# A change to a kernel

A Trainium2 kernel in raw Bass. Each change is traced through the code before it is run; then its result is given, and at the end why.

## The inputs

From the reference program:

~~~python
kernel_name = 'mk_flamingo_gated_d2_seqx_r8_b441f3'
~~~

The reference program's inputs, by name, type and shape:

~~~text
x: float32 [64, 128, 128]
ctx_1024: float32 [64, 77, 128]
mask_Bx1xSxS2_if1: int32 [64, 1, 128, 77]
mask_BxS2_ff1: float32 [64, 77]
g_xattn: float32 [2]
g_ffn: float32 [2]
L0_xattn_Wv: float32 [128, 128]
L0_xattn_Wk: float32 [128, 128]
L0_xattn_Wq: float32 [128, 128]
L0_xattn_Wo: float32 [128, 128]
L0_xattn_bo: float32 [128]
L0_ffn_router_w: float32 [128, 8]
L0_ffn_up_w: float32 [8, 128, 512]
L0_ffn_down_w: float32 [8, 512, 128]
L1_xattn_Wq: float32 [128, 128]
L1_xattn_bq: float32 [128]
L1_xattn_Wk: float32 [128, 128]
L1_xattn_bk: float32 [128]
L1_xattn_Wv: float32 [128, 128]
L1_xattn_bv: float32 [128]
L1_xattn_Wo: float32 [128, 128]
L1_xattn_bo: float32 [128]
L1_ffn_rw1: float32 [128, 512]
L1_ffn_rb1: float32 [512]
L1_ffn_rw2: float32 [512, 8]
L1_ffn_rb2: float32 [8]
L1_ffn_W1: float32 [8, 128, 512]
L1_ffn_b1: float32 [8, 512]
L1_ffn_W2: float32 [8, 512, 128]
L1_ffn_b2: float32 [8, 128]
~~~

## The kernel

This version passes the check below. Parts that the changes do not touch are left out, as marked.

~~~python
from contextlib import ExitStack
import numpy as np
import concourse.bass as bass
from concourse import mybir
F32 = mybir.dt.float32
F16 = mybir.dt.float16
BF16 = mybir.dt.bfloat16
I32 = mybir.dt.int32
ALU = mybir.AluOpType
ACT = mybir.ActivationFunctionType
AX = mybir.AxisListType.X
B, S, D = 64, 128, 128
K2 = 77
H, HD = 16, 8
G = 4
E, HID = 8, 512
C = HID // 128
TB = 4
# ... lines 19 to 24 stand in the diff
EPS = 1e-5
BQ, BK, BV, BO1, BO0, B2, RB2 = 0, 512, 1024, 1152, 1280, 1408, 1408 + E * D
NBIAS = RB2 + E
C_ID, C_NQ, C_NK, C_SEL, C_UP, C_LOW, C_HALF, C_EPS = 0, 128, 129, 130, 133, 197, 261, 265
NCONST = C_EPS + TB
def wait(eng, sem, value):
    if isinstance(value, int) and value <= 0:
        return
    eng.wait_ge(sem, value)
def loaded(i, p):
    return 8 * (i - p) + 16
def flamingo(nc, x, ctx_in, mask0, mask1, gates_in, consts, wq, wk, wv, wo, biases, rw0, up, down, rw1, rw2, b1, rb1, out):
    with ExitStack() as ctx:
        def sb(name, shape, dt):
            return ctx.enter_context(nc.sbuf_tensor(name, shape, dt))
        def sem(name):
            return ctx.enter_context(nc.semaphore(name))
        made = {}
        def shared_sem(name):
            if name not in made:
                made[name] = sem(name)
            return made[name]
        x_all = sb("x_all", [128, B, D], F32)
        cst = sb("cst", [128, NCONST], F32)
        ident_bf = sb("ident_bf", [128, 128], BF16)
        ones_all = sb("ones_all", [128, 128], BF16)
        ones_bf = ones_all[0:3, :]
        tg = sb("tg", [128, 4], F32)
# ... lines 53 to 56 left out
        bias_bf = sb("bias_bf", [3, NBIAS], BF16)
# ... lines 58 to 64 left out
        rw0_hl = sb("rw0_hl", [128, 2, E], F16)
        rw1_hl = sb("rw1_hl", [128, 2, HID], F16)
        rw2_hl = sb("rw2_hl", [128, 2, C, E], F16)
# ... lines 68 to 73 left out
        xn = sb("xn", [128, 2, D], F32)
# ... lines 75 to 79 left out
        v_s = sb("v_s", [K2, 2, H, 32], F32)
        mx = sb("mx", [128, H], F32)
        sd = sb("sd", [128, 4, G, K2], F32)
        NP, NPT = H * K2, H * 128
        shared = sb("shared", [128, max(NP + NPT, 2 * C * TOK)], F32)
        p_s = shared[:, 0:NP].rearrange("q (j g k) -> q j g k", j=4, g=G)
        pt_s = shared[0:K2, NP:NP + NPT].rearrange("k (j g q) -> k j g q", j=4, g=G)
# ... lines 87 to 93 stand in the diff
        h32 = sb("h32", [128, C, TOK], F32)
        h_hl = shared[:, 0:2 * C * TOK].bitcast(F16).rearrange("p (a t c n) -> p a t c n", a=2, t=2, c=C)
        lg = sb("lg", [128, TB, E], F32)
        cmp_a = sb("cmp_a", [128, TB, E, E], F32)
        cmp_b = sb("cmp_b", [128, TB, E, E], F32)
        rank = sb("rank", [128, TB, E], F32)
        lmax = sb("lmax", [128, TB], F32)
        lsum = sb("lsum", [128, TB], F32)
        gate = sb("gate", [128, B, E], F32)
        ps_s = ctx.enter_context(nc.psum_tensor("ps_s", [128, 4, 512], F32))
        ps_a = ctx.enter_context(nc.psum_tensor("ps_a", [128, 512], F32))
        ps_b = ctx.enter_context(nc.psum_tensor("ps_b", [128, 512], F32))
        ps_6 = ctx.enter_context(nc.psum_tensor("ps_6", [128, 512], F32))
        ps_7 = ctx.enter_context(nc.psum_tensor("ps_7", [128, 512], F32))
        ident = cst[:, C_ID:C_ID + 128]
# ... lines 109 to 112 left out
        progs = {k: [] for k in ("sp", "act", "dve", "pool", "pe")}
        def setup_sp(sp):
            sp.dma_start(cst[:, :], consts).then_inc(m["setup_ld"], 16)
            sp.dma_start(tg[:, :], gates_in.partition_broadcast(128)).then_inc(m["setup_ld"], 16)
# ... lines 117 to 130 left out
        rb1_f = small_w[:, o:o + C]
# ... lines 132 to 149 left out
        def setup_dve(dve):
# ... lines 151 to 157 left out
            nc.vector.tensor_scalar(wq_s[:, :, :, :], wq_s[:, :, :, :], float(INV), None, ALU.mult).then_inc(m["const_ok"], 1)
# ... lines 159 to 180 left out
            sp.wait_ge(m["const_ok"], NCONST_OK)
            for k in range(3):
                sp.dma_start(pen1[k:k + 1, :, :], pen_parts[:, k, :]).then_inc(m["pen_moved"], 16)
        def attention(layer):
            o = layer * B
            n = ("x_ld0", "x_ld1", "ctx_ld0", "ctx_ld1", "mask_ld0", "mask_ld1", "pen", "st1", "st2", "st3", "st4", "xn", "xct", "xct_ev", "q", "q_hi", "q_st",
                 "kv", "v_ev", "k_hi", "k_st", "s", "mx", "sd", "p", "pt0", "pt1", "pt2", "pt3", "pe0", "pe1", "pe2", "pe3",
# ... lines 188 to 195 stand in the diff
                    sp.dma_start(x_all[:, bass.ds(i - o, 1), :], x[bass.ds(i - o, 1), :, :].rearrange("b s d -> s b d")).then_inc(s[f"x_ld{p}"], 16)
                wait(sp, s["xct"], xct_of(i - 2))
                sp.dma_start(ctx_s[:, p, :], ctx_in[bass.ds(i - o, 1), :, :].rearrange("b s d -> s (b d)")).then_inc(s[f"ctx_ld{p}"], 16)
                if layer == 0:
                    wait(sp, s["pen"], i - 1)
                    sp.dma_start(mask_s[:, p, :], mask0[bass.ds(i - o, 1), 0, :, :].rearrange("b s k -> s (b k)")).then_inc(s[f"mask_ld{p}"], 16)
            def sp_prog(sp):
# ... lines 203 to 209 stand in the diff
                    pen_sp(sp)
                with sp.Fori(o + 2, o + B - 1, 2) as i:
                    load(sp, i, 0)
                    load(sp, i + 1, 1)
            def pool_batch(pool, i, p):
                if layer == 0:
                    wait(pool, s[f"mask_ld{p}"], loaded(i, p))
                    wait(pool, s["s"], i - 1)
                wait(pool, s["st2"], i + 1)
                nc.gpsimd.tensor_tensor(rstd[:, p, :], mv[:, p, 1:2], cst[:, C_EPS:C_EPS + 1], ALU.add).then_inc(s["st3"], 1)
                if layer == 0:
# ... lines 221 to 234 stand in the diff
                pe.wait_ge(s[f"ctx_ld{p}"], loaded(i, p))
                nc.tensor.transpose(ps_7[:, 128:256], xn[:, p, :], ident)
                return nc.tensor.transpose(ps_7[:, 256:256 + K2], ctx_s[:, p, :], ident[0:K2, 0:K2])
            def prob_transposes(j, sem_):
                ps = (ps_a, ps_b)[j % 2]
# ... lines 240 to 249 stand in the diff
                        o_ = ps_6[:, g * 128:(g + 1) * 128]
                        mm = nc.tensor.matmul(o_, wq_s[:, layer, g, :], xc_t[:, p, 128:256], start=True, stop=layer == 0)
                        if layer:
                            mm = nc.tensor.matmul(o_, bias_bf[:, BQ + g * 128:BQ + (g + 1) * 128], ones_bf[:, :], start=False, stop=True)
                    mm.then_inc(s["q"], 1)
                if tail:
                    pe.wait_ge(s["pe2"], t + 1)
                    pe.wait_ge(s["pe3"], t + 1)
                    for g in range(G):
                        for j in range(4):
# ... lines 260 to 266 stand in the diff
                        nc.tensor.matmul(o_, wk_s[:, layer, g, :], xc_t[:, p, 256:256 + K2], start=True, stop=layer == 0)
                        if layer:
                            nc.tensor.matmul(o_, bias_bf[:, BK + g * 128:BK + (g + 1) * 128], ones_bf[:, 0:K2], start=False, stop=True)
                    o_ = ps_6[0:K2, G * K2:G * K2 + 128]
                    mm = nc.tensor.matmul(o_, xc_t[:, p, 256:256 + K2], wv_s[:, layer, :], start=True, stop=layer == 0)
                    if layer:
                        mm = nc.tensor.matmul(o_, ones_bf[:, 0:K2], bias_bf[:, BV:BV + 128], start=False, stop=True)
                    mm.then_inc(s["kv"], 1)
                if tail:
                    pe.wait_ge(s["u_ev"], t + 1)
                    wait(pe, s["x_new"], t)
                    for g in range(G):
                        mm = nc.tensor.transpose(ps_7[:, g * 128:(g + 1) * 128], u_s[:, g, :], ident)
                    mm.then_inc(s["ut"], 1)
                if mid:
                    pe.wait_ge(s["p"], k + 1)
# ... lines 283 to 298 stand in the diff
                    wait(pe, s["sd"], i)
                    for j in range(4):
                        o_ = ps_s[:, j, 0:G * K2].rearrange("q (g k) -> q g k", g=G)
                        if layer == 0:
                            nc.tensor.matmul(o_, ident_bf[:, :], pen0[:, p:p + 1, :].broadcast_to([128, G, K2]), start=True, stop=True)
                        else:
                            nc.tensor.matmul(o_, ones_all[:, :], pen1[:, bass.ds(i - o, 1), :].broadcast_to([128, G, K2]), start=True, stop=True)
                    for g in range(G):
                        for j in range(4):
                            r = 32 * j
                            mm = nc.tensor.matmul(ps_s[:, j, g * K2:(g + 1) * K2], q_st[r:r + 32, g, :], k_st[r:r + 32, g, :],
                                                  start=False, stop=True, skip_group_check=True)
                    mm.then_inc(s["s"], 1)
                if tail:
                    pe.wait_ge(s["xct_ev"], xct_of(i + 1))
                    nc.tensor.matmul(ps_7[:, 0:128], xc_t[:, q, 0:128], wo_s[:, layer, :], start=True, stop=False)
                    bo = BO1 if layer else BO0
                    nc.tensor.matmul(ps_7[:, 0:128], ones_bf[:, :], bias_bf[:, bo:bo + 128], start=False, stop=True).then_inc(s["o"], 1)
                if mid:
# ... lines 318 to 333 stand in the diff
                    pe.wait_ge(m["const_ok"], NCONST_OK)
# ... lines 335 to 368 stand in the diff
                    nc.scalar.activation(pt_s[:, j, :, :].rearrange("k g q -> k (g q)"), ps[0:K2, :], ACT.Copy).then_inc(s[f"pe{j}"], 1)
# ... lines 370 to 388 stand in the diff
                if layer == 0:
                    wait(dve, s[f"x_ld{p}"], loaded(i, p))
                wait(dve, s["xn"], i - 1)
                nc.vector.bn_stats(stats[:, p, :], xb).then_inc(s["st1"], 1)
            def norm_aggregate(p):
                nc.vector.bn_aggr(mv[:, p, :], stats[:, p, :]).then_inc(s["st2"], 1)
            def normalise(dve, i, p, n):
                wait(dve, s["st1"], n)
                wait(dve, s["st4"], i + 1)
# ... lines 398 to 420 stand in the diff
                    nc.vector.reciprocal(rden[:, :], ut[:, :, HD]).then_inc(s["rden"], 1)
# ... lines 422 to 453 stand in the diff
            progs["pe"].append(pe_prog)
            progs["act"].append(act_prog)
# ... lines 456 to 592 stand in the diff
        def experts(layer):
            o = layer * NBLK
            n = ("w_ld", "w_hi", "w_lo", "up", "h_ev", "h_hi", "h_lo", "y", "x_new")
            s = {k: shared_sem("f_" + k) for k in n}
            ups = [shared_sem(f"f_up{c}") for c in range(C)]
# ... lines 598 to 607 stand in the diff
            def split_weights(act, dve):
                for k, dst in enumerate((up_hl[:, :, :, :], down_hl[:, :, :, :, :].rearrange("p t e c d -> p t e (c d)"))):
                    if act is not None:
                        act.wait_ge(s["w_ld"], 16 * (2 * layer + k + 1))
                        nc.scalar.activation(dst[:, 0], stage[:, :, :], ACT.Copy).then_inc(s["w_hi"], 1)
                    else:
                        dve.wait_ge(s["w_hi"], 2 * layer + k + 1)
                        nc.vector.tensor_tensor(dst[:, 1], stage[:, :, :], dst[:, 0], ALU.subtract).then_inc(s["w_lo"], 1)
            def pe_prog(pe):
                pe.wait_ge(m["phase_end"], base)
                pe.wait_ge(s["w_lo"], 2 * layer + 2)
                def up_products(i, e, u):
                    for c in range(C):
                        wait(pe, evs[c], u)
                        for k, (a, w) in enumerate(((0, 0), (1, 0), (0, 1))):
                            mm = nc.tensor.matmul(ps_s[:, c, :], up_hl[:, w, e, c * 128:(c + 1) * 128],
                                                  xt_hl[:, a, bass.ds((i - o) * TOK, TOK)], start=k == 0, stop=k == 2)
                        mm.then_inc(ups[c], 1)
                def down_products(e, u):
                    ps = (ps_a, ps_b)[e % 2]
                    pe.wait_ge(los[C - 1], u + 1)
                    wait(pe, s["x_new"], u - 1)
# ... lines 630 to 658 left out
            def act_prog(act):
                act.wait_ge(m["phase_end"], base)
                split_weights(act, None)
                with act.Fori(o, o + NBLK) as i:
                    for e in range(E):
                        u = i * E + e
                        for c in range(C):
                            act.wait_ge(ups[c], u + 1)
                            act.wait_ge(los[c], u)
                            if layer:
                                nc.scalar.activation(h32[:, c, :], ps_s[:, c, :], ACT.Relu, bias=b1_f[:, e, c:c + 1]).then_inc(evs[c], 1)
                            else:
                                nc.scalar.activation(h32[:, c, :], ps_s[:, c, :], ACT.Gelu_apprx_tanh).then_inc(evs[c], 1)
                phase_end(act)
            def pool_prog(pool):
                pool.wait_ge(m["phase_end"], base)
                phase_end(pool)
            def dve_prog(dve):
                dve.wait_ge(m["phase_end"], base)
                split_weights(None, dve)
                def hidden(e, u):
                    for c in range(C):
                        dve.wait_ge(evs[c], u + 1)
                        if c == 0:
                            wait(dve, s["y"], u - 1)
                        nc.vector.tensor_copy(h_hl[:, e % 2, 0, c, :], h32[:, c, :]).then_inc(his[c], 1)
                        dve.wait_ge(his[c], u + 1)
                        nc.vector.tensor_tensor(h_hl[:, e % 2, 1, c, :], h32[:, c, :], h_hl[:, e % 2, 0, c, :], ALU.subtract).then_inc(los[c], 1)
                def residual(i, e, u):
                    ps = (ps_a, ps_b)[e % 2]
                    dve.wait_ge(s["y"], u + 1)
                    wait(dve, s["x_new"], u)
                    for b in range(TB):
                        xb = x_all[:, bass.ds((i - o) * TB + b, 1), :].rearrange("s b d -> s (b d)")
                        gb = gate[:, bass.ds((i - o) * TB + b, 1), e:e + 1].rearrange("s b e -> s (b e)")
                        ins = nc.vector.scalar_tensor_tensor(xb, ps[:, b * 128:(b + 1) * 128], gb, xb, ALU.mult, ALU.add)
                    ins.then_inc(s["x_new"], 1)
                hidden(0, o * E)
                for e in range(E):
                    hidden((e + 1) % 2, o * E + e + 1)
                    residual(o, e, o * E + e)
                with dve.Fori(o + 1, o + NBLK - 1) as i:
                    for e in range(E):
                        hidden((e + 1) % 2, i * E + e + 1)
                        residual(i, e, i * E + e)
                i = o + NBLK - 1
                for e in range(E):
                    if e < E - 1:
                        hidden((e + 1) % 2, i * E + e + 1)
                    residual(i, e, i * E + e)
                phase_end(dve)
            progs["sp"].append(sp_prog)
            progs["pool"].append(pool_prog)
            progs["pe"].append(pe_prog)
            progs["act"].append(act_prog)
# ... lines 714 to 723 stand in the diff
        @block.sync
        def _(sp):
            for f in progs["sp"]:
                f(sp)
            store(sp)
        @block.gpsimd
# ... lines 730 to 756 left out
        both = [stack(a[f"L{l}_xattn_{name}"], G).T.reshape(D, G, 128) for l in range(2)]
# ... lines 758 to 760 left out
    bias = np.concatenate([
        stack(a["L1_xattn_bq"], 0), stack(a["L1_xattn_bk"], 0), a["L1_xattn_bv"], a["L1_xattn_bo"], a["L0_xattn_bo"],
        a["L1_ffn_b2"].reshape(-1), a["L1_ffn_rb2"]])
# ... lines 764 to 792 left out
~~~

## The check

Each version is built for the chip and then run in the instruction-level simulator with its race detector on. The run must end, and the outputs must be finite and agree with the reference within bounds. A version can fail by a data race, a semaphore race, a deadlock, NaN or inf, wrong values, a read of memory that it has not written, or a refusal by the build. The simulator fills memory that was never written with NaN and refuses most reads of bytes that still belong to an earlier tile.

## Change 1, to the kernel above

~~~diff
--- before.py
+++ after.py
@@ -19,6 +19,7 @@
 NBLK = B // TB
 TOK = TB * S
 TOPK = (4, 2)
+FREE = 320
 INV = 1.0 / np.sqrt(np.float32(HD))
 PEN0 = float(-1e20 * INV)
 FMIN = float(np.finfo(np.float32).min)
@@ -87,7 +88,8 @@
         u_s = sb("u_s", [128, G, 128], F32)
         rden = sb("rden", [128, H], F32)
         an = sb("an", [128, H, HD], F32)
-        xn4 = sb("xn4", [128, 2, TB, D], F32)
+        xn4 = sb("xn4", [128, TB, D], F32)
+        hr_hl = sb("hr_hl", [128, 2, C, 128], F16)
         wide = sb("wide", [128, B * S], F32)
         xt_hl = wide[:, :].bitcast(F16).rearrange("p (a n) -> p a n", a=2)
         bias_f = wide[0:3, 0:3 * NBIAS].rearrange("p (a n) -> p a n", a=3)
@@ -188,8 +190,27 @@
                  "u", "u_ev", "ut", "rden", "an", "o", "x_new")
             s = {k: shared_sem("a_" + k) for k in n}
             neg_q, neg_k = cst[:, C_NQ:C_NQ + 1], cst[:, C_NK:C_NK + 1]
+            CHAIN = 3 if layer else 1
+            rn = ("st", "st2", "st3", "st4", "xn", "xt", "hi", "lo", "hid", "h_ev", "h_hi", "h_lo", "l", "lg", "lmax", "sub", "exp",
+                  "cmp", "cmq", "cms", "rank", "sel", "prod", "sum", "rec", "gate")
+            z = {k: shared_sem("r_" + k) for k in rn}
+            OR = layer * NBLK
             def xct_of(i):
                 return i + 1 + 3 * layer
+            def on(i):
+                return not isinstance(i, int) or o <= i < o + B
+            def block_on(r):
+                return not isinstance(r, int) or OR <= r < OR + NBLK
+            def steps(eng, f):
+                for r in (0, 1):
+                    for b in range(TB):
+                        f(eng, OR + r, b)
+                with eng.Fori(OR + 2, OR + NBLK - 1) as r:
+                    for b in range(TB):
+                        f(eng, r, b)
+                for r in (NBLK - 1, NBLK, NBLK + 1):
+                    for b in range(TB):
+                        f(eng, OR + r, b)
             def load(sp, i, p):
                 if layer == 0:
                     wait(sp, s["st1"], i - 1)
@@ -203,7 +224,7 @@
                 if layer == 0:
                     setup_sp(sp)
                 else:
-                    sp.wait_ge(m["phase_end"], 3 * 4)
+                    sp.wait_ge(m["phase_end"], 2 * 4)
                 load(sp, o, 0)
                 load(sp, o + 1, 1)
                 if layer == 0:
@@ -221,14 +242,22 @@
                     nc.gpsimd.tensor_scalar(pen0[:, p, :], mask_s[:, p, :], 0, PEN0, ALU.is_equal, ALU.mult).then_inc(s["pen"], 1)
                 wait(pool, s["st3"], i + 1)
                 nc.gpsimd.tensor_tensor(rstd[:, p, :], rstd[:, p, :], cst[:, C_HALF:C_HALF + 1], ALU.pow).then_inc(s["st4"], 1)
+            def pool_step(pool, r, b):
+                i = r * TB + b
+                if b == 2 and block_on(r - 1):
+                    R = r - 1
+                    pool.wait_ge(z["st2"], R + 1)
+                    nc.gpsimd.tensor_tensor(rs4[:, :, 0], mv4[:, :, 1], cst[:, C_EPS:C_EPS + TB], ALU.add).then_inc(z["st3"], 1)
+                    pool.wait_ge(z["st3"], R + 1)
+                    nc.gpsimd.tensor_tensor(rs4[:, :, 0], rs4[:, :, 0], cst[:, C_HALF:C_HALF + TB], ALU.pow).then_inc(z["st4"], 1)
+                if on(i + 2):
+                    pool_batch(pool, i + 2, b % 2)
             def pool_prog(pool):
                 if layer == 0:
                     setup_pool(pool)
                 pool_batch(pool, o, 0)
                 pool_batch(pool, o + 1, 1)
-                with pool.Fori(o + 2, o + B - 1, 2) as i:
-                    pool_batch(pool, i, 0)
-                    pool_batch(pool, i + 1, 1)
+                steps(pool, pool_step)
                 phase_end(pool)
             def next_transposes(pe, i, p):
                 pe.wait_ge(s["xn"], i + 1)
@@ -240,10 +269,44 @@
                 for g in range(G):
                     mm = nc.tensor.transpose(ps[0:K2, g * 128:(g + 1) * 128], p_s[:, j, g, :], ident)
                 mm.then_inc(sem_, 1)
-            def front(pe, i, p, mid, tail):
+            def token_transposes(pe, R):
+                pe.wait_ge(z["xn"], R + 1)
+                if layer:
+                    wait(pe, z["h_ev"], R * TB - o)
+                for b in range(TB):
+                    mm = nc.tensor.transpose(ps_s[:, b, FREE:FREE + 128], xn4[:, b, :], ident)
+                mm.then_inc(z["xt"], 1)
+            def router_hidden(pe, R, b):
+                if b == 0:
+                    pe.wait_ge(z["hi"], R + 1)
+                    pe.wait_ge(z["lo"], R + 1)
+                else:
+                    pe.wait_ge(z["h_ev"], R * TB - o + b)
+                for c in range(C):
+                    for k, (a, w) in enumerate(((0, 0), (1, 0), (0, 1))):
+                        mm = nc.tensor.matmul(ps_s[:, c, FREE:FREE + 128], rw1_hl[:, w, c * 128:(c + 1) * 128],
+                                              xt_hl[:, a, bass.ds((R - OR) * TOK + b * 128, 128)], start=k == 0, stop=k == 2)
+                mm.then_inc(z["hid"], 1)
+            def router_logits(pe, R, b):
+                o_ = ps_s[:, 0, FREE + 128 + b * E:FREE + 128 + (b + 1) * E]
+                if layer == 0:
+                    for k, (a, w) in enumerate(((0, 0), (0, 1), (1, 0))):
+                        mm = nc.tensor.matmul(o_, xt_hl[:, a, bass.ds((R - OR) * TOK + b * 128, 128)], rw0_hl[:, w, :],
+                                              start=k == 0, stop=k == 2)
+                else:
+                    pe.wait_ge(z["h_lo"], R * TB - o + b + 1)
+                    nc.tensor.matmul(o_, ones_bf[:, :], bias_bf[:, RB2:RB2 + E], start=True, stop=False)
+                    for c in range(C):
+                        for k, (a, w) in enumerate(((0, 0), (0, 1), (1, 0))):
+                            mm = nc.tensor.matmul(o_, hr_hl[:, a, c, :], rw2_hl[:, w, c, :], start=False, stop=c == C - 1 and k == 2)
+                mm.then_inc(z["l"], 1)
+            def pe_step(pe, r, b):
+                i = r * TB + b
+                p = b % 2
                 q = 1 - p
                 k, t = i - 1, i - 2
-                if front_on(i):
+                mid, tail = on(k), on(t)
+                if on(i):
                     pe.wait_ge(s["xct_ev"], xct_of(i))
                     wait(pe, s["k_st"], i)
                     for g in range(G):
@@ -260,7 +323,11 @@
                             mm = nc.tensor.matmul(ps_a[32 * j:32 * j + 32, g * 128:(g + 1) * 128], v_s[:, p, 4 * g + j, :],
                                                   pt_s[:, j, g, :], start=True, stop=True)
                     mm.then_inc(s["u"], 1)
-                if front_on(i):
+                if b == 3 and block_on(r - 1):
+                    token_transposes(pe, r - 1)
+                if layer and b < 3 and block_on(r - 2):
+                    router_hidden(pe, r - 2, b + 1)
+                if on(i):
                     pe.wait_ge(s["q_st"], i + 1)
                     for g in range(G):
                         o_ = ps_6[:, g * K2:(g + 1) * K2]
@@ -283,16 +350,25 @@
                     prob_transposes(0, s["pt0"])
                     wait(pe, s["pe3"], k)
                     prob_transposes(1, s["pt1"])
+                if layer and block_on(r - 2):
+                    router_logits(pe, r - 2, b)
+                if layer and b == 3 and block_on(r - 1):
+                    router_hidden(pe, r - 1, 0)
+                if not layer and b == 0 and block_on(r - 2):
+                    pe.wait_ge(z["hi"], r - 1)
+                    pe.wait_ge(z["lo"], r - 1)
+                    for b_ in range(TB):
+                        router_logits(pe, r - 2, b_)
                 if tail:
                     pe.wait_ge(s["an"], t + 1)
                     mm = nc.tensor.transpose(ps_7[:, 0:128], an[:, :, :].rearrange("q h d -> q (h d)"), ident)
-                if front_on(i + 1):
+                if on(i + 1):
                     if not tail:
                         pe.wait_ge(s["xct_ev"], xct_of(i))
                     mm = next_transposes(pe, i + 1, q)
-                if tail or front_on(i + 1):
+                if tail or on(i + 1):
                     mm.then_inc(s["xct"], 1)
-                if front_on(i):
+                if on(i):
                     pe.wait_ge(s["k_st"], i + 1)
                     if layer == 0:
                         pe.wait_ge(s["pen"], i + 1)
@@ -318,16 +394,6 @@
                     for j in (2, 3):
                         pe.wait_ge(s[f"pe{j - 2}"], k + 1)
                         prob_transposes(j, s[f"pt{j}"])
-            def front_on(i):
-                return not isinstance(i, int) or i < o + B
-            def steps(eng, f):
-                for i in range(4):
-                    f(eng, o + i, i % 2, i > 0, i > 1)
-                with eng.Fori(o + 4, o + B - 3, 2) as i:
-                    f(eng, i, 0, True, True)
-                    f(eng, i + 1, 1, True, True)
-                for i in range(B - 2, B + 2):
-                    f(eng, o + i, i % 2, i < B + 1, True)
             def pe_prog(pe):
                 if layer == 0:
                     pe.wait_ge(m["setup_ld"], NLD)
@@ -335,34 +401,49 @@
                     pe.wait_ge(m["bias_ok"], BIAS_STEPS)
                 else:
                     pe.wait_ge(m["pen_moved"], 48)
-                    pe.wait_ge(m["phase_end"], 3 * 4)
+                    pe.wait_ge(m["phase_end"], 2 * 4)
                 next_transposes(pe, o, 0).then_inc(s["xct"], 1)
-                steps(pe, front)
+                steps(pe, pe_step)
                 phase_end(pe)
             def evacuate_transposes(act, i, p, first, last):
                 act.wait_ge(s["xct"], xct_of(i))
                 nc.scalar.activation(xc_t[:, p, first:last], ps_7[:, first:last], ACT.Copy).then_inc(s["xct_ev"], 1)
-            def act_batch(act, i, p, mid, tail):
+            def router_relu(act, R, b):
+                act.wait_ge(z["hid"], R * TB - o + b + 1)
+                wait(act, z["h_lo"], R * TB - o + b)
+                for c in range(C):
+                    ins = nc.scalar.activation(h32[:, c, 0:128], ps_s[:, c, FREE:FREE + 128], ACT.Relu, bias=rb1_f[:, c:c + 1])
+                ins.then_inc(z["h_ev"], 1)
+            def act_step(act, r, b):
+                i = r * TB + b
+                p = b % 2
                 q = 1 - p
                 k, t = i - 1, i - 2
-                if front_on(i):
+                mid, tail = on(k), on(t)
+                if on(i):
                     act.wait_ge(s["q"], i + 1)
                     wait(act, s["q_st"], i)
                     nc.scalar.activation(q_hi[:, :, :].rearrange("p g q -> p (g q)"), ps_6[:, :], ACT.Copy).then_inc(s["q_hi"], 1)
                 if tail:
                     act.wait_ge(s["u"], t + 1)
                     nc.scalar.activation(u_s[:, :, :].rearrange("p g q -> p (g q)"), ps_a[:, :], ACT.Copy).then_inc(s["u_ev"], 1)
+                if b == 3 and block_on(r - 1):
+                    act.wait_ge(z["xt"], r)
+                    nc.scalar.activation(xt_hl[:, 0, bass.ds((r - 1 - OR) * TOK, TOK)].rearrange("d (b s) -> d b s", b=TB),
+                                         ps_s[:, :, FREE:FREE + 128], ACT.Copy).then_inc(z["hi"], 1)
                 if mid:
                     act.wait_ge(s["sd"], k + 1)
                     wait(act, s["pt3"], k)
                     nc.scalar.activation(p_s[:, :, :, :].rearrange("q j g k -> q (j g k)"), sd[:, :, :, :].rearrange("q j g k -> q (j g k)"),
                                          ACT.Exp).then_inc(s["p"], 1)
-                if front_on(i):
+                if on(i):
                     act.wait_ge(s["kv"], i + 1)
                     nc.scalar.activation(v_s[:, p, :, 0:HD], ps_6[0:K2, G * K2:G * K2 + 128].rearrange("k (h d) -> k h d", h=H),
                                          ACT.Copy).then_inc(s["v_ev"], 1)
                     wait(act, s["k_st"], i)
                     nc.scalar.activation(k_hi[:, :, :].rearrange("p g k -> p (g k)"), ps_6[:, 0:G * K2], ACT.Copy).then_inc(s["k_hi"], 1)
+                if layer and b < 3 and block_on(r - 2):
+                    router_relu(act, r - 2, b + 1)
                 def evacuate(j):
                     act.wait_ge(s[f"pt{j}"], k + 1)
                     ps = (ps_a, ps_b)[j % 2]
@@ -370,19 +451,25 @@
                 if mid:
                     evacuate(0)
                     evacuate(1)
-                if tail or front_on(i + 1):
-                    evacuate_transposes(act, i + 1, q, 0 if tail else 128, 256 + K2 if front_on(i + 1) else 128)
+                if tail or on(i + 1):
+                    evacuate_transposes(act, i + 1, q, 0 if tail else 128, 256 + K2 if on(i + 1) else 128)
+                if layer and b == 3 and block_on(r - 1):
+                    router_relu(act, r - 1, 0)
                 if mid:
                     evacuate(2)
+                if b == CHAIN and block_on(r - 2):
+                    act.wait_ge(z["sub"], r - 1)
+                    nc.scalar.activation(lg[:, :, :], lg[:, :, :], ACT.Exp).then_inc(z["exp"], 1)
+                if mid:
                     evacuate(3)
             def act_prog(act):
                 if layer == 0:
                     setup_act(act)
                     act.wait_ge(m["const_ok"], NCONST_OK)
                 else:
-                    act.wait_ge(m["phase_end"], 3 * 4)
+                    act.wait_ge(m["phase_end"], 2 * 4)
                 evacuate_transposes(act, o, 0, 128, 256 + K2)
-                steps(act, act_batch)
+                steps(act, act_step)
                 phase_end(act)
             def norm_stats(dve, i, p):
                 xb = x_all[:, bass.ds(i - o, 1), :].rearrange("s b d -> s (b d)")
@@ -398,23 +485,86 @@
                 wait(dve, s["xct"], xct_of(i - 2))
                 nc.vector.tensor_scalar(xn[:, p, :], x_all[:, bass.ds(i - o, 1), :].rearrange("s b d -> s (b d)"), mv[:, p, 0:1], rstd[:, p, :],
                                         ALU.subtract, ALU.mult).then_inc(s["xn"], 1)
-            def dve_batch(dve, i, p, mid, tail):
+            def router_pick(dve, R):
+                dve.wait_ge(z["l"], (R - OR) * 4 + 4 + 4 * OR)
+                nc.vector.tensor_copy(lg[:, :, :].rearrange("p b e -> p (b e)"), ps_s[:, 0, FREE + 128:FREE + 128 + TB * E]).then_inc(z["lg"], 1)
+                dve.wait_ge(z["lg"], R + 1)
+                mine = lg[:, :, :].unsqueeze(3).broadcast_to([128, TB, E, E])
+                other = lg[:, :, :].unsqueeze(2).broadcast_to([128, TB, E, E])
+                for b in range(TB):
+                    nc.vector.tensor_tensor(cmp_a[:, b], other[:, b], mine[:, b], ALU.is_gt)
+                    ins = nc.vector.tensor_tensor(cmp_b[:, b], other[:, b], mine[:, b], ALU.is_equal)
+                ins.then_inc(z["cmp"], 1)
+                nc.vector.tensor_reduce(lmax[:, :], lg[:, :, :], AX, ALU.max).then_inc(z["lmax"], 1)
+                dve.wait_ge(z["lmax"], R + 1)
+                nc.vector.tensor_tensor(lg[:, :, :], lg[:, :, :], lmax[:, :].unsqueeze(2).broadcast_to([128, TB, E]), ALU.subtract).then_inc(z["sub"], 1)
+                dve.wait_ge(z["cmp"], R + 1)
+                low = cst[:, C_LOW:C_LOW + 64].rearrange("p (a b) -> p a b", a=E)
+                for b in range(TB):
+                    ins = nc.vector.tensor_tensor(cmp_b[:, b], cmp_b[:, b], low, ALU.mult)
+                ins.then_inc(z["cmq"], 1)
+                dve.wait_ge(z["cmq"], R + 1)
+                nc.vector.tensor_tensor(cmp_a[:, :, :, :], cmp_a[:, :, :, :], cmp_b[:, :, :, :], ALU.add).then_inc(z["cms"], 1)
+                dve.wait_ge(z["cms"], R + 1)
+                nc.vector.tensor_reduce(rank[:, :, :], cmp_a[:, :, :, :], AX, ALU.add).then_inc(z["rank"], 1)
+                dve.wait_ge(z["rank"], R + 1)
+                nc.vector.tensor_scalar(rank[:, :, :], rank[:, :, :], float(TOPK[layer]), None, ALU.is_lt).then_inc(z["sel"], 1)
+            def router_gates(dve, R):
+                dve.wait_ge(z["sel"], R + 1)
+                dve.wait_ge(z["exp"], R + 1)
+                nc.vector.tensor_tensor(lg[:, :, :], lg[:, :, :], rank[:, :, :], ALU.mult).then_inc(z["prod"], 1)
+                dve.wait_ge(z["prod"], R + 1)
+                nc.vector.tensor_reduce(lsum[:, :], lg[:, :, :], AX, ALU.add).then_inc(z["sum"], 1)
+                dve.wait_ge(z["sum"], R + 1)
+                nc.vector.reciprocal(lsum[:, :], lsum[:, :]).then_inc(z["rec"], 1)
+                dve.wait_ge(z["rec"], R + 1)
+                nc.vector.scalar_tensor_tensor(gate[:, bass.ds((R - OR) * TB, TB), :], lg[:, :, :], tg[:, 2 + layer:3 + layer],
+                                               lsum[:, :].unsqueeze(2).broadcast_to([128, TB, E]), ALU.mult, ALU.mult).then_inc(z["gate"], 1)
+            def router_split(dve, R, b):
+                dve.wait_ge(z["h_ev"], R * TB - o + b + 1)
+                wait(dve, z["l"], R * TB + b)
+                nc.vector.tensor_copy(hr_hl[:, 0], h32[:, :, 0:128]).then_inc(z["h_hi"], 1)
+                dve.wait_ge(z["h_hi"], R * TB - o + b + 1)
+                nc.vector.tensor_tensor(hr_hl[:, 1], h32[:, :, 0:128], hr_hl[:, 0], ALU.subtract).then_inc(z["h_lo"], 1)
+            def token_rows(R, b):
+                return x_all[:, bass.ds((R - OR) * TB + b, 1), :].rearrange("s b d -> s (b d)")
+            def dve_step(dve, r, b):
+                i = r * TB + b
+                p = b % 2
                 q = 1 - p
                 t = i - 2
-                if front_on(i):
+                tail = on(t)
+                if on(i):
                     dve.wait_ge(s["q_hi"], i + 1)
                     nc.vector.scalar_tensor_tensor(q_st[:, :, :].rearrange("p g q -> p (g q)"), q_hi[:, :, :].rearrange("p g q -> p (g q)"), neg_q,
                                                    ps_6[:, :], ALU.mult, ALU.add).then_inc(s["q_st"], 1)
-                if front_on(i + 2):
+                if b == 2 and block_on(r - 1):
+                    dve.wait_ge(s["x_new"], t)
+                    for b_ in range(TB):
+                        ins = nc.vector.bn_stats(st4[:, b_, :], token_rows(r - 1, b_))
+                    ins.then_inc(z["st"], 1)
+                if on(i + 2):
                     norm_stats(dve, i + 2, p)
-                if front_on(i + 1):
-                    normalise(dve, i + 1, q, i + 3 if front_on(i + 2) else 0)
-                if front_on(i + 2):
+                if on(i + 1):
+                    normalise(dve, i + 1, q, i + 3 if on(i + 2) else 0)
+                if on(i + 2):
                     norm_aggregate(p)
-                if front_on(i):
+                if layer and block_on(r - 2):
+                    router_split(dve, r - 2, b)
+                if on(i):
                     dve.wait_ge(s["k_hi"], i + 1)
                     nc.vector.scalar_tensor_tensor(k_st[:, :, :].rearrange("p g k -> p (g k)"), k_hi[:, :, :].rearrange("p g k -> p (g k)"), neg_k,
                                                    ps_6[:, 0:G * K2], ALU.mult, ALU.add).then_inc(s["k_st"], 1)
+                if b == 2 and block_on(r - 1):
+                    dve.wait_ge(z["st"], r)
+                    nc.vector.memset(lmax[:, :], 0.0)
+                    for b_ in range(TB):
+                        ins = nc.vector.bn_aggr(mv4[:, b_, :], st4[:, b_, :])
+                    ins.then_inc(z["st2"], 1)
+                if b == 3 and block_on(r - 1):
+                    dve.wait_ge(z["hi"], r)
+                    xt = xt_hl[:, :, bass.ds((r - 1 - OR) * TOK, TOK)].rearrange("d a (b s) -> d a b s", b=TB)
+                    nc.vector.tensor_tensor(xt[:, 1], ps_s[:, :, FREE:FREE + 128], xt[:, 0], ALU.subtract).then_inc(z["lo"], 1)
                 if tail:
                     dve.wait_ge(s["ut"], t + 1)
                     ut = ps_7[:, :].rearrange("q (h r) -> q h r", r=32)
@@ -422,32 +572,41 @@
                     dve.wait_ge(s["rden"], t + 1)
                     nc.vector.tensor_tensor(an[:, :, :], ut[:, :, 0:HD], rden[:, :].unsqueeze(2).broadcast_to([128, H, HD]),
                                             ALU.mult).then_inc(s["an"], 1)
+                if b == CHAIN and block_on(r - 2):
+                    router_pick(dve, r - 2)
                 sc = ps_s[:, :, 0:G * K2].rearrange("q j (g k) -> q j g k", g=G)
-                if front_on(i):
+                if on(i):
                     dve.wait_ge(s["s"], i + 1)
                     nc.vector.tensor_reduce(mx[:, :].rearrange("q (j g) -> q j g", j=4), sc, AX, ALU.max).then_inc(s["mx"], 1)
                 if tail:
                     dve.wait_ge(s["o"], t + 1)
                     xb = x_all[:, bass.ds(t - o, 1), :].rearrange("s b d -> s (b d)")
                     nc.vector.scalar_tensor_tensor(xb, ps_7[:, 0:128], tg[:, layer:layer + 1], xb, ALU.mult, ALU.add).then_inc(s["x_new"], 1)
-                if front_on(i):
+                if b == 2 and block_on(r - 1):
+                    dve.wait_ge(z["st4"], r)
+                    for b_ in range(TB):
+                        ins = nc.vector.tensor_scalar(xn4[:, b_, :], token_rows(r - 1, b_), mv4[:, b_, 0:1], rs4[:, b_, :], ALU.subtract, ALU.mult)
+                    ins.then_inc(z["xn"], 1)
+                if on(i):
                     dve.wait_ge(s["mx"], i + 1)
                     wait(dve, s["p"], i)
                     nc.vector.tensor_tensor(sd[:, :, :, :], sc, mx[:, :].rearrange("q (j g) -> q j g", j=4).unsqueeze(3).broadcast_to([128, 4, G, K2]),
                                             ALU.subtract).then_inc(s["sd"], 1)
+                if b == CHAIN and block_on(r - 2):
+                    router_gates(dve, r - 2)
             def dve_prog(dve):
                 if layer == 0:
                     setup_dve(dve)
                     dve.wait_ge(m["const_ok"], NCONST_OK)
                 else:
-                    dve.wait_ge(m["phase_end"], 3 * 4)
+                    dve.wait_ge(m["phase_end"], 2 * 4)
                 norm_stats(dve, o, 0)
                 norm_stats(dve, o + 1, 1)
                 dve.wait_ge(s["st1"], o + 2)
                 norm_aggregate(0)
                 norm_aggregate(1)
                 normalise(dve, o, 0, 0)
-                steps(dve, dve_batch)
+                steps(dve, dve_step)
                 phase_end(dve)
             progs["sp"].append(sp_prog)
             progs["pool"].append(pool_prog)
@@ -456,137 +615,6 @@
             progs["dve"].append(dve_prog)
         def phase_end(eng):
             eng.drain().then_inc(m["phase_end"], 1)
-        def router(layer):
-            o = layer * NBLK
-            n = ("st", "st2", "st3", "st4", "xn", "xt", "hi", "lo", "h", "h_ev", "h_hi", "h_lo", "l", "lg", "lmax", "sub", "exp",
-                 "cmp", "cmq", "cms", "cmt", "rank", "sel", "prod", "sum", "rec", "gate")
-            s = {k: shared_sem("r_" + k) for k in n}
-            base = (1 + 3 * layer) * 4 if layer == 0 else 4 * 4
-            def pool_prog(pool):
-                pool.wait_ge(m["phase_end"], base)
-                with pool.Fori(o, o + NBLK) as i:
-                    pool.wait_ge(s["st2"], i + 1)
-                    nc.gpsimd.tensor_tensor(rs4[:, :, 0], mv4[:, :, 1], cst[:, C_EPS:C_EPS + TB], ALU.add).then_inc(s["st3"], 1)
-                    pool.wait_ge(s["st3"], i + 1)
-                    nc.gpsimd.tensor_tensor(rs4[:, :, 0], rs4[:, :, 0], cst[:, C_HALF:C_HALF + TB], ALU.pow).then_inc(s["st4"], 1)
-                phase_end(pool)
-            def pe_prog(pe):
-                pe.wait_ge(m["phase_end"], base)
-                with pe.Fori(o, o + NBLK) as i:
-                    pe.wait_ge(s["xn"], i + 1)
-                    pe.wait_ge(s["lo"], i)
-                    for b in range(TB):
-                        mm = nc.tensor.transpose(ps_6[:, b * 128:(b + 1) * 128], xn4[:, 0, b, :], ident)
-                    mm.then_inc(s["xt"], 1)
-                    pe.wait_ge(s["hi"], i + 1)
-                    pe.wait_ge(s["lo"], i + 1)
-                    if layer == 0:
-                        pe.wait_ge(s["lg"], i)
-                        for b in range(TB):
-                            for k, (a, w) in enumerate(((0, 0), (0, 1), (1, 0))):
-                                mm = nc.tensor.matmul(ps_7[:, b * E:(b + 1) * E], xt_hl[:, a, bass.ds((i - o) * TOK + b * 128, 128)],
-                                                      rw0_hl[:, w, :], start=k == 0, stop=k == 2)
-                        mm.then_inc(s["l"], 1)
-                    else:
-                        pe.wait_ge(s["h_ev"], i - o)
-                        for c in range(C):
-                            for k, (a, w) in enumerate(((0, 0), (1, 0), (0, 1))):
-                                mm = nc.tensor.matmul(ps_s[:, c, :], rw1_hl[:, w, c * 128:(c + 1) * 128],
-                                                      xt_hl[:, a, bass.ds((i - o) * TOK, TOK)], start=k == 0, stop=k == 2)
-                        mm.then_inc(s["h"], 1)
-                        pe.wait_ge(s["h_lo"], i - o + 1)
-                        pe.wait_ge(s["lg"], i)
-                        for b in range(TB):
-                            o_ = ps_7[:, b * E:(b + 1) * E]
-                            nc.tensor.matmul(o_, ones_bf[:, :], bias_bf[:, RB2:RB2 + E], start=True, stop=False)
-                            for c in range(C):
-                                for k, (a, w) in enumerate(((0, 0), (0, 1), (1, 0))):
-                                    mm = nc.tensor.matmul(o_, h_hl[:, 0, a, c, b * 128:(b + 1) * 128], rw2_hl[:, w, c, :],
-                                                          start=False, stop=c == C - 1 and k == 2)
-                        mm.then_inc(s["l"], 1)
-                phase_end(pe)
-            def act_prog(act):
-                act.wait_ge(m["phase_end"], base)
-                with act.Fori(o, o + NBLK) as i:
-                    act.wait_ge(s["xt"], i + 1)
-                    nc.scalar.activation(xt_hl[:, 0, bass.ds((i - o) * TOK, TOK)], ps_6[:, :], ACT.Copy).then_inc(s["hi"], 1)
-                    if layer:
-                        act.wait_ge(s["h"], i - o + 1)
-                        act.wait_ge(s["h_lo"], i - o)
-                        for c in range(C):
-                            ins = nc.scalar.activation(h32[:, c, :], ps_s[:, c, :], ACT.Relu, bias=rb1_f[:, c:c + 1])
-                        ins.then_inc(s["h_ev"], 1)
-                    act.wait_ge(s["sub"], i + 1)
-                    nc.scalar.activation(lg[:, :, :], lg[:, :, :], ACT.Exp).then_inc(s["exp"], 1)
-                phase_end(act)
-            def dve_prog(dve):
-                dve.wait_ge(m["phase_end"], base)
-                up_tri = cst[:, C_UP:C_UP + 64].rearrange("p (a b) -> p a b", a=E).unsqueeze(1).broadcast_to([128, TB, E, E])
-                with dve.Fori(o, o + NBLK) as i:
-                    dve.wait_ge(s["xn"], i)
-                    for b in range(TB):
-                        xb = x_all[:, bass.ds((i - o) * TB + b, 1), :].rearrange("s b d -> s (b d)")
-                        ins = nc.vector.bn_stats(st4[:, b, :], xb)
-                    ins.then_inc(s["st"], 1)
-                    dve.wait_ge(s["st"], i + 1)
-                    nc.vector.memset(lmax[:, :], 0.0)
-                    for b in range(TB):
-                        ins = nc.vector.bn_aggr(mv4[:, b, :], st4[:, b, :])
-                    ins.then_inc(s["st2"], 1)
-                    dve.wait_ge(s["st4"], i + 1)
-                    dve.wait_ge(s["xt"], i)
-                    for b in range(TB):
-                        xb = x_all[:, bass.ds((i - o) * TB + b, 1), :].rearrange("s b d -> s (b d)")
-                        ins = nc.vector.tensor_scalar(xn4[:, 0, b, :], xb, mv4[:, b, 0:1], rs4[:, b, :], ALU.subtract, ALU.mult)
-                    ins.then_inc(s["xn"], 1)
-                    dve.wait_ge(s["hi"], i + 1)
-                    nc.vector.tensor_tensor(xt_hl[:, 1, bass.ds((i - o) * TOK, TOK)], ps_6[:, :], xt_hl[:, 0, bass.ds((i - o) * TOK, TOK)],
-                                            ALU.subtract).then_inc(s["lo"], 1)
-                    if layer:
-                        dve.wait_ge(s["h_ev"], i - o + 1)
-                        dve.wait_ge(s["l"], i)
-                        nc.vector.tensor_copy(h_hl[:, 0, 0], h32[:, :, :]).then_inc(s["h_hi"], 1)
-                        dve.wait_ge(s["h_hi"], i - o + 1)
-                        nc.vector.tensor_tensor(h_hl[:, 0, 1], h32[:, :, :], h_hl[:, 0, 0], ALU.subtract).then_inc(s["h_lo"], 1)
-                    dve.wait_ge(s["l"], i + 1)
-                    dve.wait_ge(s["gate"], i)
-                    nc.vector.tensor_copy(lg[:, :, :].rearrange("p b e -> p (b e)"), ps_7[:, 0:TB * E]).then_inc(s["lg"], 1)
-                    dve.wait_ge(s["lg"], i + 1)
-                    mine = lg[:, :, :].unsqueeze(3).broadcast_to([128, TB, E, E])
-                    other = lg[:, :, :].unsqueeze(2).broadcast_to([128, TB, E, E])
-                    for b in range(TB):
-                        nc.vector.tensor_tensor(cmp_a[:, b], other[:, b], mine[:, b], ALU.is_gt)
-                        ins = nc.vector.tensor_tensor(cmp_b[:, b], other[:, b], mine[:, b], ALU.is_equal)
-                    ins.then_inc(s["cmp"], 1)
-                    nc.vector.tensor_reduce(lmax[:, :], lg[:, :, :], AX, ALU.max).then_inc(s["lmax"], 1)
-                    dve.wait_ge(s["cmp"], i + 1)
-                    low = cst[:, C_LOW:C_LOW + 64].rearrange("p (a b) -> p a b", a=E)
-                    for b in range(TB):
-                        ins = nc.vector.tensor_tensor(cmp_b[:, b], cmp_b[:, b], low, ALU.mult)
-                    ins.then_inc(s["cmq"], 1)
-                    dve.wait_ge(s["cmq"], i + 1)
-                    nc.vector.tensor_tensor(cmp_a[:, :, :, :], cmp_a[:, :, :, :], cmp_b[:, :, :, :], ALU.add).then_inc(s["cms"], 1)
-                    dve.wait_ge(s["cms"], i + 1)
-                    nc.vector.tensor_reduce(rank[:, :, :], cmp_a[:, :, :, :], AX, ALU.add).then_inc(s["rank"], 1)
-                    dve.wait_ge(s["lmax"], i + 1)
-                    nc.vector.tensor_tensor(lg[:, :, :], lg[:, :, :], lmax[:, :].unsqueeze(2).broadcast_to([128, TB, E]), ALU.subtract).then_inc(s["sub"], 1)
-                    dve.wait_ge(s["rank"], i + 1)
-                    nc.vector.tensor_scalar(rank[:, :, :], rank[:, :, :], float(TOPK[layer]), None, ALU.is_lt).then_inc(s["sel"], 1)
-                    dve.wait_ge(s["sel"], i + 1)
-                    dve.wait_ge(s["exp"], i + 1)
-                    nc.vector.tensor_tensor(lg[:, :, :], lg[:, :, :], rank[:, :, :], ALU.mult).then_inc(s["prod"], 1)
-                    dve.wait_ge(s["prod"], i + 1)
-                    nc.vector.tensor_reduce(lsum[:, :], lg[:, :, :], AX, ALU.add).then_inc(s["sum"], 1)
-                    dve.wait_ge(s["sum"], i + 1)
-                    nc.vector.reciprocal(lsum[:, :], lsum[:, :]).then_inc(s["rec"], 1)
-                    dve.wait_ge(s["rec"], i + 1)
-                    nc.vector.scalar_tensor_tensor(gate[:, bass.ds((i - o) * TB, TB), :], lg[:, :, :], tg[:, 2 + layer:3 + layer],
-                                                   lsum[:, :].unsqueeze(2).broadcast_to([128, TB, E]), ALU.mult, ALU.mult).then_inc(s["gate"], 1)
-                phase_end(dve)
-            progs["pool"].append(pool_prog)
-            progs["pe"].append(pe_prog)
-            progs["act"].append(act_prog)
-            progs["dve"].append(dve_prog)
         st4 = sb("st4", [128, TB, 6], F32)
         mv4 = sb("mv4", [128, TB, 2], F32)
         rs4 = sb("rs4", [128, TB, 1], F32)
@@ -598,10 +626,10 @@
             evs = [shared_sem(f"f_ev{c}") for c in range(C)]
             his = [shared_sem(f"f_hi{c}") for c in range(C)]
             los = [shared_sem(f"f_lo{c}") for c in range(C)]
-            base = (2 + 3 * layer) * 4
+            base = (1 + 2 * layer) * 4
             def sp_prog(sp):
                 if layer:
-                    sp.wait_ge(m["phase_end"], 3 * 4)
+                    sp.wait_ge(m["phase_end"], 2 * 4)
                 sp.dma_start(stage[:, :, :], up[layer]).then_inc(s["w_ld"], 16)
                 sp.wait_ge(s["w_lo"], 2 * layer + 1)
                 sp.dma_start(stage[:, :, :], down[layer]).then_inc(s["w_ld"], 16)
@@ -714,10 +742,9 @@
             progs["dve"].append(dve_prog)
         for layer in range(2):
             attention(layer)
-            router(layer)
             experts(layer)
         def store(sp):
-            sp.wait_ge(m["phase_end"], 6 * 4)
+            sp.wait_ge(m["phase_end"], 4 * 4)
             for k in range(8):
                 sp.dma_start(out[k * 8:(k + 1) * 8].rearrange("b s d -> s b d"), x_all[:, k * 8:(k + 1) * 8, :]).then_inc(m["out_st"], 16)
             sp.wait_ge(m["out_st"], 128)
~~~

### Trace

1. Hunks in order.
- `FREE = 320`: column offset in the four `ps_s` banks.
- `xn4` loses its slot axis; new `hr_hl` [128, 2, C, 128] F16.
- `CHAIN`, semaphores `z`, `on`, `block_on`, and `steps` over blocks r of TB = 4.
- `phase_end` waits become 2·4, (1+2·layer)·4 and 4·4.
- `pool_step`: router `rs4` at b == 2.
- PE: `token_transposes` and `router_hidden` write `ps_s[:, *, 320:448]`; `router_logits` writes `ps_s[:, 0, 448:480]`.
- ACT: `router_relu`, the `hi` copy, `Exp` of `lg`.
- DVE: statistics, `xn4`, `lo`, `router_split`, `router_pick`, `router_gates`.
- `router()` and its call are removed.

2. Shapes and counts. Scores use columns 0:308 (`G * K2` = 4·77), hidden 320:448, logits 448:480 of 512. The bytes are disjoint, the banks shared. `steps` runs r = 0, 1, a loop over 2..14, then 15, 16, 17. In the loop `r` is symbolic, so `on` and `block_on` return true; i+2 reaches 61 < 64 and r−2 starts at 0, both in range. Four engines call `phase_end` per phase and four phases remain, giving 4, 8, 12, 16, the new constants. `z["l"]` gets four increments per block, so `router_pick` waits for 4R+4: 4 at R = 0, 64 at R = 15, 68 at R = 16. `z["h_ev"]` counts in layer 1 only: `R * TB - o + b` is 1 for R = 16, b = 1. All agree.

3. Layer 0, block 0 statistics. Step (r=1, b=2) has i = 6, t = 4. `dve.wait_ge(s["x_new"], t)` asks for 4, so rows 0..3 are updated; the fourth increment came in step i = 5. Then `st` 1, `st2` 1, Pool `st3`, `st4` 1, and `xn4` under `z["st4"] >= 1`. Pool's wait on `z["st2"]` precedes `pool_batch(i+2)`, and DVE needs that batch's `st4` only in step i+1: no cycle.

4. Written-bits. Do router matmuls with `start=True` break a score group? The Trainium skill, "PSUM — Partial Sum Buffer", states that a first matmul clears the bits of its whole bank, not the data. In PE program order all router matmuls of a step come before the pen matmuls and the `start=False` score matmuls, with nothing between those two sets. Each logits group of layer 1 (bias `start=True`, then twelve products) is contiguous. Earlier logits columns lose bits only and stay readable. Values hold.

5. Bank sharing, step (r=1, b=3), i = 7, layer 0. `token_transposes(pe, 0)` writes `ps_s[:, b, 320:448]` in all four banks. Its only wait is `pe.wait_ge(z["xn"], R + 1)`, value 1. In DVE step i = 6 the order is:
- `tensor_scalar(xn4...)` with `ins.then_inc(z["xn"], 1)`;
- then `nc.vector.tensor_tensor(sd[:, :, :, :], sc, ...)`, which reads `ps_s[:, :, 0:308]` and increments `s["sd"]` to 7.

Does PE wait for `sd` = 7 before the transposes? `wait(pe, s["sd"], i)` stands late in step 7, before the pen matmuls. `pe.wait_ge(s["p"], k + 1)` (7, which implies `sd` = 7) stands under `if mid`, also after the transposes. The earlier printed waits of step 7:
- `s["k_st"] >= 7` is incremented in DVE step 6 before `xn4`.
- `s["xct_ev"] >= xct_of(7)` comes from ACT step 6 and rests on PE step 6's `xct`.
- `pe2`, `pe3 >= 6` come from ACT step 6's evacuations of batch 5, resting on `p` = 6, so `sd` = 6 only.

None reaches `sd` = 7. `z["xn"]` fires just ahead of the `sd` read, so PE writes the banks with nothing ordering it against DVE's read of them.

6. Do disjoint columns save it? The same PSUM page states that two engines on one bank and quadrant collide even at different addresses, and that guards must go by bank. The transposes write 128 partitions and `sc` spans 128 partitions in banks 0..3. Every quadrant overlaps, so the pair is a bank conflict.

7. ACT, same step. `act.wait_ge(z["xt"], r)` and the copy out of `ps_s[:, :, FREE:FREE + 128]` are placed before `act.wait_ge(s["sd"], k + 1)`. Since `xt` does not imply `sd` = 7, ACT's read is also unordered against DVE's `sd` read. That page counts read against read as a collision too.

8. `lo` read against the pen matmuls of step 7. DVE reads `ps_s[:, :, 320:448]` after the `k_st` instruction that increments `s["k_st"]` to 8. PE waits `s["k_st"] >= i + 1` = 8, then writes banks 0..3. What orders `lo` first? PE passes `pe.wait_ge(s["an"], t + 1)` = 6 earlier, and the `an` instruction follows `lo` in DVE's program. That increment is not on the `lo` instruction itself, so the order leans on DVE's queue; the step is left weaker than step 5 and ranks below it.

9. Layer 0 logits, step (r=2, b=0), i = 8. `router_logits` waits `hi`, `lo >= 1` and follows `s["p"] >= 8`, hence `sd` = 8; bank 0 has no score reader then. `router_pick` runs at b = 1, i = 9, after `an` is incremented to 8. PE, released by `an` = 8, `k_st` = 10 and `sd` = 9, writes the pen matmul into bank 0 while `tensor_copy(lg, ps_s[:, 0, 448:480])` may be reading. PE never waits on `z["lg"]`; the removed `pe.wait_ge(s["lg"], i)` had a different bank to guard. This is a second conflict, two steps later.

10. Removed waits. `dve.wait_ge(s["xt"], i)` before rewriting `xn4` is gone; the `z["hi"]` wait of the previous block implies `xt`, which covers it. `dve.wait_ge(s["gate"], i)` before rewriting `lg` is gone; four steps of DVE waits lie between. `memset(lmax)` at b = 2 follows its last reader, whose `sub` increment is implied by the `exp` wait in `router_gates`. In `router_pick` the in-place subtract on `lg` now precedes `dve.wait_ge(z["cmp"], ...)`, with the `lmax` wait between; possible at most, and later than step 5.

11. First writes and operands. `hr_hl` is written in `router_split` before `z["h_lo"]` releases PE. `h32[:, c, 0:128]` is written by `router_relu`. Each new DVE instruction takes at most one PSUM input; Pool touches SBUF only. `wide` holds both `bias_f` and `xt_hl`; the setup lines that order their uses are left out. Space: `xn4` frees 2048 bytes, `hr_hl` takes 2048.

12. Layer 1. `router_hidden(r - 2, b + 1)` sits at the same early point, under `z["h_ev"]` only. `router_relu` for b = 0 runs at step b = 3 after `evacuate_transposes`, beside the pen and score matmuls into the same banks. More conflicts of the same kind, met later.

13. Weighing. Counts, written-bits and operands close, and no deadlock was found. The first fault is in layer 0, i = 7: the PE transposes into `ps_s` have no order against DVE's `sd` read of the same banks on any schedule, followed by steps 7 and 9. The forecast is a data race by PSUM bank conflict.

Verdict before the run: it fails with a data race (chance of passing: 17 in 100).

### Result

The version failed with a data race.

~~~text
PsumBankConflict: PSUM bank conflict (core 0): PE WRITE(ps_s) and the earlier DVE READ(ps_s) both use PSUM bank 0, partitions 0-31, and nothing orders them: the earlier instruction is DVE instruction #105 and engine PE is only synchronized with DVE instructions through #104.
Prior Instruction I-1846 : DVE TensorTensor wait:S[a_p]>=6 out=[dt.float32@sd_set:[[1232, 128], [1, 1232]]] in=[dt.float32@ps_s_set:[[2048, 128], [512, 4], [1, 308]], dt.float32@mx_set:[[16, 128], [1, 16], [0, 77]]] op=AluOpType.subtract  update:S[a_sd]++1
Current Instruction I-5378 :  PE Matmult wait:S[r_xn]>=1 out=[dt.float32@ps_s_set+320:[[2048, 128], [1, 128]]] in=[dt.float32@cst_set:[[269, 128], [1, 128]], dt.float32@xn4_set:[[512, 128], [1, 128]]] start_tensor_calc=True stop_tensor_calc=True is_transpose=True tile_size=(128, 128) tile_position=(0, 0) 
~~~

## Trying a fix

Step 5 found it: PE I-5378, released by `r_xn` >= 1, writes bank 0 while DVE #105, the `sd` read, is unordered past #104. PE must wait for `sd`. Steps 9 and 12 name the siblings, so `lg`, `lo` and `h_ev` need PE waits before its other `ps_s` writes.

~~~diff
--- before.py
+++ after.py
@@ -324,4 +324,6 @@
                                                   pt_s[:, j, g, :], start=True, stop=True)
                     mm.then_inc(s["u"], 1)
+                if mid and (layer or b == 3):
+                    pe.wait_ge(s["sd"], k + 1)
                 if b == 3 and block_on(r - 1):
                     token_transposes(pe, r - 1)
@@ -352,5 +354,11 @@
                     prob_transposes(1, s["pt1"])
                 if layer and block_on(r - 2):
+                    if b < 3:
+                        pe.wait_ge(z["h_ev"], (r - 2) * TB - o + b + 2)
+                    elif block_on(r - 1):
+                        pe.wait_ge(z["lo"], r)
                     router_logits(pe, r - 2, b)
+                if b == CHAIN and block_on(r - 2):
+                    pe.wait_ge(z["lg"], r - 1)
                 if layer and b == 3 and block_on(r - 1):
                     router_hidden(pe, r - 1, 0)
@@ -369,4 +377,6 @@
                 if tail or on(i + 1):
                     mm.then_inc(s["xct"], 1)
+                if layer and b == 3 and block_on(r - 1):
+                    pe.wait_ge(z["h_ev"], (r - 1) * TB - o + 1)
                 if on(i):
                     pe.wait_ge(s["k_st"], i + 1)
~~~

The `sd` wait orders the score read before the token transposes and hidden products; `lg`, `lo` and `h_ev` order the pick, split and Relu reads before PE returns to those banks. Each awaited increment rests only on earlier PE work, and `mid` keeps the drained steps from asking `sd` for more than its total. No space is added. Left-out setup lines that share `wide`, or a miscounted wait in layer 1, remain the risk; a pass is likelier. Chance of passing: 79 in 100.

The patched version passed the check.

The patch cures the fault: the reported pair is ordered and the check passes, though the patched version was not run on a chip. The `lg`, `lo` and `h_ev` waits were not tested alone. "Steps 9 and 12 name the siblings" omits the `lo` subtract. Step 8 treats it for layer 0 against the pen matmuls; the added `lo` wait guards it in layer 1 against `router_logits(r - 2, 3)`, a pair that no step names. The overlap of the `sd` read with the token transposes is given up, and in the first block of either layer, and for `b` < 3 in layer 1's second block, the new `sd` wait guards no router write. Writing `xn4` below the `sd` subtract would also order the reported pair.

## Why change 1 failed

The rule that decides the case comes from the Trainium skill, "PSUM — Partial Sum Buffer": two engines on one bank and 32-partition quadrant at once collide even at different columns, with a `PSUM_COLLISION` error and mostly wrong data for the reader. A chip would be harmed whenever the two overlap (not run).

The `sd` read also stands in the original kernel, where the transposes went to `ps_6` in a separate router phase behind `phase_end`.

The trace in hindsight. Steps 5 and 6 decided it and named the reported pair.

Step 9, "a second conflict, two steps later", holds by reading, though the message does not report it; the patched version adds `pe.wait_ge(z["lg"], r - 1)`. Step 7 closes through the new `sd` wait, since `xt` then implies `sd` = 7. The two conflicts that step 12 names get waits on `sd` and `h_ev`.

Step 8's worry is lighter than it was ranked. The message counts PE as synchronized with DVE "through #104", so a later DVE increment covers the earlier instructions. The patched version still leaves layer 0's `lo` read before the pen matmuls to the `an` wait, and it passed.

Step 11 left the `wide` ordering to omitted lines. Step 10's `lg` ordering within `router_pick` is unchanged in the patched version.

To carry over. When a change moves a matmul or transpose output into spare columns of a PSUM bank that another engine reads, check that each new access is ordered, directly or through a chain of waits, against every other engine's accesses to the same bank and quadrant before and after it. A wait on its own input is enough only where it implies that order.
